# A change to a kernel

A Trainium2 kernel in raw Bass. Each change is traced through the code before it is run; then its result is given, and at the end why.

## The inputs

From the reference program:

~~~python
kernel_name = 'mk_adaln_d2_jaxref_r8_f7acf5'
~~~

The reference program's inputs, by name, type and shape:

~~~text
L0_attn_x: float32 [2, 1024, 256]
L0_attn_Wq: float32 [256, 256]
L0_attn_bq: float32 [256]
L0_attn_Wk: float32 [256, 256]
L0_attn_bk: float32 [256]
L0_attn_Wv: float32 [256, 256]
L0_attn_bv: float32 [256]
L0_ffn_gate_w: float32 [64, 256]
L0_ffn_gu_w: float32 [64, 128, 256]
L0_ffn_dp_w: float32 [64, 256, 64]
L0_ffn_sh_gate_w: float32 [64, 256]
L0_ffn_sh_up_w: float32 [64, 256]
L0_ffn_sh_down_w: float32 [256, 64]
L0_ffn_sh_gate1_w: float32 [1, 256]
L0_c: float32 [2, 256]
L0_wmod: float32 [256, 1536]
L1_attn_W_query: float32 [256, 256]
L1_attn_W_key: float32 [256, 256]
L1_attn_W_value: float32 [256, 256]
L1_attn_W_out: float32 [256, 256]
L1_attn_b_out: float32 [256]
L1_ffn_W_q: float32 [256, 128]
L1_ffn_keys: float32 [2, 64, 64]
L1_ffn_down_embed: float32 [512, 256]
L1_ffn_up_embed: float32 [512, 256]
L1_ffn_gate_w: float32 [256, 1024]
L1_ffn_up_w: float32 [256, 1024]
L1_ffn_down_w: float32 [1024, 256]
L1_c: float32 [2, 256]
L1_wmod: float32 [256, 1536]
~~~

## The kernel

This version passes the check below. Parts that the changes do not touch are left out, as marked.

~~~python
from contextlib import ExitStack
import concourse.bass as bass
from concourse import mybir
F32 = mybir.dt.float32
F32R = mybir.dt.float32r
BF16 = mybir.dt.bfloat16
U32 = mybir.dt.uint32
ALU = mybir.AluOpType
ACT = mybir.ActivationFunctionType
AX = mybir.AxisListType
P = 128
BATCH, SEQ, D = 2, 1024, 256
T = BATCH * SEQ
NT = T // P
TB = SEQ // P
KC = D // P
GW = 512
NG = T // GW
GB = SEQ // GW
EPS = 1e-5
E0, I0, TOPK = 64, 64, 8
PAIRS0 = E0 // 2 + 1
HEADS, HD = 16, 16
# ... lines 24 to 27 left out
SA, CA_, GA, SB_, CB, GB_ = range(6)
# ... lines 29 to 31 left out
C_ID, C_MS, C_MT, C_BLK, C_IOTA, C_RANK, C_SEL, C_SELR = 0, 128, 256, 384, 392, 456, 464, 976
C_N = 1104
def bc(ap, axis, n):
    v = ap.unsqueeze(axis)
    shape = list(v.shape)
    shape[axis] = n
    return v.to_broadcast(shape)
class Tick:
    def __init__(self, sem):
        self.sem, self.n = sem, 0
# ... lines 42 to 47 left out
def build(nc, a):
    ctx = ExitStack()
    held = []
    def sem(name):
        held.append(nc.alloc_semaphore(name=name))
        return held[-1]
# ... lines 54 to 57 left out
    def sb(stack, name, shape, dt=F32):
        return stack.enter_context(nc.sbuf_tensor(name, shape, dt))
    with ctx:
        wt_dram = nc.dram_tensor("router_weights_t", (2 * PAIRS0, T), F32, kind="Internal").ap()
        qk_dram = nc.dram_tensor("qk_parts", (2, 3, BATCH * D, SEQ), BF16, kind="Internal").ap()
        ctx_dram = nc.dram_tensor("context_t", (BATCH * HEADS * CXR, SEQ), F32, kind="Internal").ap()
        rz_dram = nc.dram_tensor("inverse_sums", (BATCH * HEADS, SEQ), F32, kind="Internal").ap()
        ps = ctx.enter_context(nc.psum_tensor("ps", [P, 8, GW], F32))
        consts = sb(ctx, "consts", [P, C_N])
# ... lines 67 to 70 left out
        h_lo = sb(ctx, "h_lo", [P, KC, T], F32R)
# ... lines 72 to 79 left out
        modc = sb(ctx, "modc", [P, 2, 12, BATCH])
        gtmp = sb(ctx, "gtmp", [P, 2, 2, 2, KC, BATCH])
# ... lines 82 to 89 left out
        def ln_pool(pool, ln, groups=range(NG)):
            for g in groups:
                pool.wait_ge(s_var, ln * NG + g + 1)
                nc.gpsimd.tensor_tensor(rstd[:, 4 * g:4 * g + 4], veps[:, 4 * g:4 * g + 4], half[:, 4 * g:4 * g + 4],
                                        ALU.pow).then_inc(s_rstd, 1)
        def ln_stats(g, link):
            for t in range(4 * g, 4 * g + 4):
                last = nc.vector.bn_stats(stats[:, t, :], x_tok[:, t, :])
            link(last)
            for t in range(4 * g, 4 * g + 4):
                last = nc.vector.bn_aggr(mv[:, t, :], stats[:, t, :])
            link(last)
            nc.vector.tensor_scalar(veps[:, 4 * g:4 * g + 4], mv[:, 4 * g:4 * g + 4, 1], EPS, None,
                                    ALU.add).then_inc(s_var, 1)
        def ln_rows(dve, g, ready, ln):
            dve.wait_ge(s_rstd, ln * NG + g + 1)
            for t in range(4 * g, 4 * g + 4):
                last = nc.vector.tensor_scalar(xn[:, t, :], x_tok[:, t, :], mv[:, t, 0:1], rstd[:, t:t + 1],
                                               ALU.subtract, ALU.mult)
            last.then_inc(ready, 1)
        def ln_transposes(g, bank):
            for c in range(KC):
                for j in range(4):
                    last = nc.tensor.transpose(ps[:, bank + c, j * P:(j + 1) * P],
                                               xn[:, 4 * g + j, c * P:(c + 1) * P], ident)
            return last
# ... lines 116 to 127 left out
        def low_h(pool, g, s_split):
            cols = slice(g * GW, (g + 1) * GW)
            pool.wait_ge(s_split, g + 1)
            return nc.gpsimd.tensor_tensor(h_lo[:, :, cols], h_t[:, :, cols], h_hi[:, :, cols].bitcast(F32),
                                           ALU.subtract)
        def chain(name, engine):
            tick = Tick(sem(name))
            def link(ins):
# ... lines 136 to 143 stand in the diff
            return last
        def guard(g, tmp, link):
            link(nc.vector.tensor_scalar(tmp[0], g, 0.0, 2.0, ALU.is_ge, ALU.mult))
# ... lines 147 to 161 stand in the diff
            wqkv = sb(st, "wqkv", [P, 3, KC, D])
            wq_hi = sb(st, "wqkv_hi", [P, 3, KC, D], F32R)
# ... lines 164 to 166 left out
            wmod = sb(st, "wmod", [P, KC, 6 * D])
# ... lines 168 to 174 left out
            probs_t = sb(st, "probs_t", [P, 2, SEQ])
            mx = sb(st, "mx", [P, NT])
            nmx = sb(st, "nmx", [P, NT])
            zs = sb(st, "zs", [P, NT])
# ... lines 179 to 186 stand in the diff
                 "a_wmod1")]
            s_proj, s_pev_a, s_pev_d, s_cb = [sem(n) for n in ("a_proj", "a_pev_act", "a_pev_dve", "a_cb")]
# ... lines 189 to 209 stand in the diff
                    nc.scalar.activation(csilu[:, :, :, :], cond[:, :, :, :], ACT.Silu).then_inc(s_csilu, 1)
                    act.wait_ge(s_wqkv, 48)
# ... lines 212 to 221 stand in the diff
                                                 bias=bqk[:, 0, m:m + 1]).then_inc(s_pev_a, 1)
                @block.vector
                def _(dve):
# ... lines 225 to 229 left out
                    dve.wait_ge(s_const, 16)
                    nc.vector.tensor_copy(cbf[:, :], consts[:, 0:384]).then_inc(s_cb, 1)
                    dve.wait_ge(s_x[0], 16)
                    ln_stats(0, link)
                    dve.wait_ge(s_x[1], 16)
                    ln_stats(1, link)
                    ln_rows(dve, 0, s_ln, 0)
# ... lines 237 to 243 stand in the diff
                            dve.wait_ge(s_x[g + 2], 16)
                            ln_stats(g + 2, link)
                        if g + 1 < NG:
                            ln_rows(dve, g + 1, s_ln, 0)
                        for m in range(KC):
                            dve.wait_ge(s_proj, 6 * g + 2 + m + 1)
                            nc.vector.tensor_scalar(kt[:, m, g * GW:(g + 1) * GW], ps[:, 4 + m, :],
                                                    bqk[:, 1, m:m + 1], None, ALU.add).then_inc(s_pev_d, 1)
                        for m in range(2):
                            dve.wait_ge(s_proj, 6 * g + 4 + m + 1)
# ... lines 254 to 259 stand in the diff
                    pool.wait_ge(s_half, 1)
                    ln_pool(pool, 0, range(2))
# ... lines 262 to 264 left out
                    for g in range(NG):
                        if g + 2 < NG:
                            ln_pool(pool, 0, (g + 2,))
                        low_h(pool, g, s_h).then_inc(s_hlo, 1)
# ... lines 269 to 276 stand in the diff
                            last = nc.tensor.matmul(ps[:, 1, b * D:(b + 1) * D], crep[:, b, k, :],
                                                    wmod[:, k, GA * D:(GA + 1) * D], start=k == 0, stop=k == KC - 1)
                    last.then_inc(s_modp, 1)
                    pe.wait_ge(s_modd, 1)
                    pe.wait_ge(s_const, 16)
                    pe.wait_ge(s_wqkv, 48)
                    pe.wait_ge(s_wlo, 1)
                    pe.wait_ge(s_ln, 1)
                    ln_transposes(0, 0).then_inc(s_lnt, 1)
                    for g in range(NG):
                        pe.wait_ge(s_h, g + 1)
                        for w in range(2):
                            for m in range(KC):
# ... lines 290 to 292 left out
                                for n, wt in enumerate((wq_hi, wq_lo)):
                                    for k in range(KC):
# ... lines 295 to 300 stand in the diff
                                for k in range(KC):
                                    last = nc.tensor.matmul(ps[:, 2 + 2 * w + m, :], wq_hi[:, w, k, m * P:(m + 1) * P],
# ... lines 303 to 311 stand in the diff
                            for i in range(2):
                                t = 4 * g + 2 * m + i
                                for n, (h, wt) in enumerate(((h_hi, wq_hi), (h_hi, wq_lo), (h_lo, wq_hi))):
                                    for k in range(KC):
                                        last = nc.tensor.matmul(ps[:, 6 + m, i * D:(i + 1) * D],
# ... lines 317 to 322 stand in the diff
            s_mod1 = sem("b_mod1")
            with nc.Block() as block:
                @block.sync
                def _(sp):
                    sp.dma_start(wmod[:, :, :], a["wmod1"].rearrange("(k p) n -> p k n", p=P)).then_inc(s_wmod1, 16)
                @block.tensor
                def _(pe):
                    def scores(t):
                        b, i = divmod(t, TB)
                        n = (i + 1) * P
                        if t >= 2:
                            pe.wait_ge(s_exp, t - 1)
# ... lines 335 to 358 left out
                    def values(t):
# ... lines 360 to 368 left out
                        last.then_inc(s_av, 1)
                    scores(0)
                    for t in range(NT):
                        if t + 1 < NT:
                            scores(t + 1)
                        if t:
# ... lines 375 to 381 stand in the diff
                @block.scalar
                def _(act):
                    for t in range(NT + 1):
                        if t < NT:
                            n = (t % TB + 1) * P
                            act.wait_ge(s_mx, t + 1)
                            if t >= 3:
                                act.wait_ge(s_pt, pt_count(t - 2) - 1)
                            nc.scalar.activation(probs[:, t % 3, 0:n],
                                                 ps[:, 2 * (t % 2):2 * (t % 2) + 2, :].rearrange("p a n -> p (a n)")[:, 0:n],
                                                 ACT.Exp, bias=nmx[:, t:t + 1], scale=D ** -0.5,
                                                 accum_out=zs[:, t:t + 1]).then_inc(s_exp, 1)
                        u = t - 1
                        if u in hi_blocks:
                            act.wait_ge(s_pt, pt_count(u) + 1)
                            if u >= 2:
                                act.wait_ge(s_av, u - 1)
# ... lines 399 to 401 left out
                def _(dve):
                    link = chain("b_dve", dve)
                    def output(u):
# ... lines 405 to 408 left out
                        nc.vector.tensor_tensor(x_tok[:, u, :], x_tok[:, u, :], att2[:, u % 2, :],
                                                ALU.add).then_inc(s_out, 1)
                    for t in range(NT + 1):
                        if t < NT:
# ... lines 413 to 417 left out
                            nc.vector.tensor_scalar(nmx[:, t:t + 1], mx[:, t:t + 1], -(D ** -0.5), None,
                                                    ALU.mult).then_inc(s_mx, 1)
                        if t >= 2:
                            output(t - 2)
                        if t >= 1:
# ... lines 423 to 425 left out
                            if u >= 2:
                                dve.wait_ge(s_av, u - 1)
# ... lines 428 to 436 stand in the diff
            E2 = E0 + 2
            gw = sb(st, "gate_w_t", [P, KC, E2])
            lg = sb(st, "logits", [P, NT, E2])
            lrep = sb(st, "lrep", [P, NT, E0])
            top = sb(st, "top", [P, NT, TOPK])
            ex = sb(st, "ex", [P, NT, E0])
            sel = sb(st, "sel", [P, NT, E0])
# ... lines 444 to 450 stand in the diff
            with nc.Block() as block:
                @block.sync
                def _(sp):
                    sp.dma_start(gw[:, :, :], a["gate0"].rearrange("(k p) e -> p k e", p=P)).then_inc(s_gw, 16)
                    for n, w in enumerate(("wq1", "wk1", "wv1")):
                        sp.dma_start(wqkv1[:, n], a[w].rearrange("(k p) n -> p k n", p=P)).then_inc(s_w1, 16)
# ... lines 457 to 463 stand in the diff
                        act.wait_ge(s_wtp, g + 1)
                        nc.scalar.copy(wt[:, g * GW:(g + 1) * GW], ps[0:E2, 6 + g % 2, :]).then_inc(s_wte, 1)
                    def exponentials(g):
                        act.wait_ge(s_exi, g + 1)
# ... lines 468 to 477 stand in the diff
                            .then_inc(s_lgc, 1)
# ... lines 479 to 489 left out
                def _(dve):
# ... lines 491 to 503 left out
                    def weigh(g):
# ... lines 505 to 511 left out
                        nc.vector.tensor_tensor(wts[:, ts, 0:E0], ex[:, ts, :], bc(zsum[:, ts], 2, E0),
                                                ALU.mult).then_inc(s_w, 1)
                    link(nc.vector.memset(wts[:, :, E0 + 1:E0 + 2], 0.0))
# ... lines 515 to 535 stand in the diff
                                            ALU.subtract)
                @block.tensor
                def _(pe):
# ... lines 539 to 547 left out
                    pe.wait_ge(s_ln, 1)
                    ln_transposes(0, 0).then_inc(s_lnt, 1)
                    for g in range(NG):
                        if g + 1 < NG:
                            pe.wait_ge(s_ln, g + 2)
# ... lines 553 to 569 left out
        def ffn(tag, layer, pairs, w_ap, weighted, side=None):
            with ExitStack() as st:
# ... lines 572 to 599 left out
                with nc.Block() as block:
                    @block.sync
                    def _(sp):
                        def load(b, q, slot):
                            fixed = isinstance(q, int)
                            first, rows_at = (q * P, q * 2) if fixed else (sp.snap(q * P), sp.snap(q * 2))
                            if not fixed or b or q >= 3:
                                sp.wait_ge(s_wlo, pairs_before(b, q) if fixed and q < 3 else
# ... lines 608 to 613 stand in the diff
                                        used = b * units
                                    sp.wait_ge(s_int, used)
                                rows = wt_dram[bass.ds(rows_at, 2), b * SEQ:(b + 1) * SEQ]
                                sp.dma_start(wbc[:, slot, :], bc(rows, 1, P // 2)).then_inc(wb_in[slot], 16)
# ... lines 618 to 626 left out
                    def _(pe):
                        def gate_up(b, u, s):
                            slot, g = s // 2, s % 2
                            cols = slice(b * SEQ + g * GW, b * SEQ + (g + 1) * GW)
# ... lines 631 to 642 left out
                        def down(b, u, s):
                            slot, g = s // 2, s % 2
                            fixed = isinstance(u, int)
# ... lines 646 to 688 left out
                    def _(act):
# ... lines 690 to 699 left out
                        def step(b, u, s):
                            if s % 2 == 0:
                                slot = (s // 2 + 1) % 3
# ... lines 703 to 813 left out
                                straight(b, u)
# ... lines 815 to 821 stand in the diff
        bo = sb(ctx, "bo", [P, KC])
        s_wo, s_z0, s_rz0, s_rst0, s_c0, s_rzb0 = [sem(f"f_{n}") for n in ("wo", "z0", "rz0", "rst0", "ctx0", "rzb0")]
        def load_sums(sp, b, ready):
            rows = ctx_dram.rearrange("(u r) n -> u r n", r=CXR)[b * HEADS:(b + 1) * HEADS, HD, :]
            sp.dma_start(z128[:, b, :], rows.rearrange("u (a n) -> u a n", a=P // HEADS)).then_inc(ready, 16)
        def load_context(sp, b, high, low, ready):
            rows = ctx_dram.rearrange("(u r) n -> u r n", r=CXR)
            for k in range(KC):
                u = b * HEADS + k * P // HD
                for dst, r in ((high, 0), (low, 32)):
                    sp.dma_start(dst[:, k, :], rows[u:u + P // HD, r:r + HD, :]).then_inc(ready, 16)
# ... lines 833 to 835 left out
        def spread_inverse(sp, b, dst, ready):
            for k in range(KC):
                u = b * HEADS + k * P // HD
                sp.dma_start(dst[:, k, :], bc(rz_dram[u:u + P // HD, :], 1, HD)).then_inc(ready, 16)
# ... lines 840 to 854 stand in the diff
            with nc.Block() as block:
                @block.sync
                def _(sp):
# ... lines 858 to 869 stand in the diff
                        act.wait_ge(s_lnt, g + 1)
                        ln_modulate(1, SA, CA_, g, 0)
                        high_h(1, SA, CA_, g, 0).then_inc(s_h, 1)
                    def second(j):
                        act.wait_ge(s_rest, j + 1)
# ... lines 875 to 880 stand in the diff
                                act.wait_ge(s_sts[j % 4], 48 * (j // 4))
                            nc.scalar.copy(part1[:, j % 4, :], ps[:, 2 + j % 4, :]).then_inc(s_p1, 1)
# ... lines 883 to 890 stand in the diff
                @block.vector
                def _(dve):
                    link = chain("e_dve", dve)
# ... lines 894 to 904 stand in the diff
                                dve.wait_ge(s_p3, j - 3)
                            nc.vector.tensor_tensor(rest[:, j % 4, :], ps[:, 2 + j % 4, :], part1[:, j % 4, :],
                                                    ALU.subtract).then_inc(s_rest, 1)
                        for t in range(4 * g, 4 * g + 4):
                            dve.wait_ge(s_vhi, t - t % 2 + 2)
                            last = nc.vector.tensor_tensor(v_tile(t)[:, :, 32:CXR], v_bank(t),
                                                           v_tile(t)[:, :, 0:HD].bitcast(F32), ALU.subtract)
                            if t % 2:
                                last.then_inc(s_v, 1)
# ... lines 914 to 932 stand in the diff
                    ln_transposes(0, 0).then_inc(s_lnt, 1)
                    for g in range(NG):
                        pe.wait_ge(s_h, g + 1)
                        for w in range(2):
                            for m in range(KC):
                                if g:
                                    pe.wait_ge(s_p1, 4 * (g - 1) + 2 * w + m + 1)
                                    pe.wait_ge(s_rest, 4 * (g - 1) + 2 * w + m + 1)
                                for n, wt in enumerate((wq_hi, wq_lo)):
                                    for k in range(KC):
# ... lines 943 to 948 stand in the diff
                                for k in range(KC):
                                    last = nc.tensor.matmul(ps[:, 2 + 2 * w + m, :], wq_hi[:, w, k, m * P:(m + 1) * P],
# ... lines 951 to 959 stand in the diff
                            for i in range(2):
                                t = 4 * g + 2 * m + i
                                for n, (h, wt) in enumerate(((h_hi, wq_hi), (h_hi, wq_lo), (h_lo, wq_hi))):
                                    for k in range(KC):
                                        last = nc.tensor.matmul(ps[:, 6 + m, i * D:(i + 1) * D],
                                                                h[:, k, t * P:(t + 1) * P], wt[:, 2, k, :],
                                                                start=n == 0 and k == 0, stop=n == 2 and k == KC - 1)
# ... lines 967 to 973 stand in the diff
            NTI = len(tiles)
# ... lines 975 to 977 left out
                     [(2, n - (NTI - EARLY))] if n >= NTI - EARLY else [] for n in range(NTI)]
# ... lines 979 to 998 stand in the diff
            def hi_count(u, n):
                own = [m for m in range(NTI) if (m in HI_DVE) == (n in HI_DVE)]
                return (s_hid if n in HI_DVE else s_hia), u * len(own) + (own.index(n) + 1)
# ... lines 1002 to 1007 left out
            def before(u, n, back):
                if n >= back:
                    return u, n - back
                return None if isinstance(u, int) and u == 0 else (u + (-1), n - back + NTI)
            with nc.Block() as block:
# ... lines 1013 to 1034 stand in the diff
                            load(it * 4 + (4 + s), s, it * (4 * NTI) + NTI * (1 + s))
                            store(it * 4 + (1 + s), (1 + s) % 2, it * 8 + 2 * (2 + s))
# ... lines 1037 to 1042 left out
                    for u in range(NU - 3, NU):
                        store(u, u % 2, 2 * u + 2)
                        if u == NU - 2:
                            sp.wait_ge(s_rz0, 1)
                            store_inverse(sp, 0, s_rst0)
                            sp.wait_ge(s_rst0, 16)
# ... lines 1049 to 1057 stand in the diff
                                continue
                            pool.wait_ge(*hi_count(u, n))
                            w = width(n)
                            nc.gpsimd.tensor_tensor(p_lo[:, n % RING, 0:w], ptile[:, n % RING, 0:w],
                                                    p_hi[:, n % RING, 0:w].bitcast(F32), ALU.subtract).then_inc(s_lop, 1)
# ... lines 1063 to 1068 left out
                def _(pe):
                    def s_item(w, u, sl, i):
                        half = (w * (TB + 1) + i) % 2
                        start = isinstance(u, int) and u == 0
                        if i < TB:
                            if i == 0:
                                pe.wait_ge(qk_in[sl], (u - sl) * (96 // 4) + 96)
# ... lines 1076 to 1112 left out
                    def av_tile(u, par, n):
                        g, j = tiles[n]
                        off = (max(4 * g, j) - 4 * g) * P
                        if n == 0:
                            pe.wait_ge(s_v, u + 1)
                        if j == 0 and not (isinstance(u, int) and u == 0):
                            pe.wait_ge(s_cx, u * 2 + (g - 1))
# ... lines 1120 to 1123 left out
                        last.then_inc(s_av, 1)
                    def unit(u, s):
                        for n in range(NTI):
                            st_tile(u, s % NS, n)
                            for v, i in ITEMS[n]:
                                if not isinstance(u, int) or u + v < NU:
                                    s_item((s + v) % 4, u + v, (s + v) % NS, i)
# ... lines 1131 to 1137 stand in the diff
                        s_item(1, 1, 1, i)
                    unit(0, 0)
# ... lines 1140 to 1147 left out
                def _(act):
                    def context(u, par, g):
                        act.wait_ge(s_av, u * NTI + (4 if g == 0 else NTI))
                        if g == 0 and not (isinstance(u, int) and u < 2):
                            act.wait_ge(s_cst[par], (u - par) * 8)
                        nc.scalar.copy(cx[:, par, g * GW:(g + 1) * GW], ps[0:CXR, 6 + g, :]).then_inc(s_cx, 1)
# ... lines 1154 to 1168 left out
                    def unit(u, s):
                        for n in range(NTI):
# ... lines 1171 to 1175 left out
                            nc.scalar.activation(ptile[:, n % RING, 0:w], ps[:, 4 + n % 2, 0:w], ACT.Exp,
                                                 scale=HD ** -0.5).then_inc(s_exp, 1)
# ... lines 1178 to 1192 left out
                    unit(NU - 1, 1)
                    high(NU - 1, NTI - 1)
# ... lines 1195 to 1201 stand in the diff
                        half = (w * (TB + 1) + i) % 2
                        k = (i + 1) * P
                        dve.wait_ge(s_si, u * (TB + 1) + (i + 1))
                        nc.vector.reduce_max(hmax[:, w % 2, i:i + 1],
                                             ps[:, 2 * half:2 * half + 2, :].rearrange("p a n -> p (a n)")[:, 0:k],
                                             AX.X).then_inc(s_mx, 1)
                    def link(ins, u, k):
                        ins.then_inc(s_dch, 1)
                        dve.wait_ge(s_dch, u * 3 + (1 + k + 1))
                    def minus_max(w, u):
                        m = hmax[:, w % 2, :]
                        parts = [mparts[:, KR + n * TB:KR + (n + 1) * TB] for n in range(3)]
                        dve.wait_ge(s_mx, u * TB + TB)
                        if not (isinstance(u, int) and u == 0):
                            dve.wait_ge(s_row, u)
# ... lines 1217 to 1275 left out
        with ExitStack() as keep:
# ... lines 1277 to 1280 left out
            with ExitStack() as mid:
                rt = sb(mid, "rt", [P, NT, 2, NKEY])
                with ExitStack() as st:
# ... lines 1284 to 1292 left out
                    s_w, s_emb, s_z, s_rz, s_rst, s_c, s_bg, s_o, s_gate, s_tr, s_add, s_cs, s_cn, s_ln, s_lnt, \
                        s_h, s_hhi, s_q, s_qe, s_r, s_rea, s_red = [sem(f"g_{n}") for n in
# ... lines 1295 to 1474 left out
                    def link(ins):
                        routing.inc(ins)
                        dve.wait_ge(routing.sem, routing.n)
# ... lines 1478 to 1546 left out
            with ExitStack() as st:
# ... lines 1548 to 1565 left out
                with nc.Block() as block:
# ... lines 1567 to 1608 left out
                    def _(dve):
                        link = chain("j_dve", dve)
                        nc.vector.tensor_copy(sel[:, :], consts[:, C_SEL:C_SEL + SELW]).then_inc(s_selr, 1)
                        for n in range(NT // 2):
                            cols = slice(n * 256, (n + 1) * 256)
# ... lines 1614 to 1622 left out
                        for j in range(units):
                            g, e = divmod(j, NE)
                            cols = slice(g * GW, (g + 1) * GW)
# ... lines 1626 to 1643 left out
                        def add(g):
# ... lines 1645 to 1665 left out
                    def _(pe):
# ... lines 1667 to 1681 left out
                        for j in range(units):
                            g, e = divmod(j, NE)
                            cols = slice(g * GW, (g + 1) * GW)
# ... lines 1685 to 1790 left out
~~~

## The check

Each version is built for the chip and then run in the instruction-level simulator with its race detector on. The run must end, and the outputs must be finite and agree with the reference within bounds. A version can fail by a data race, a semaphore race, a deadlock, NaN or inf, wrong values, a read of memory that it has not written, or a refusal by the build. The simulator fills memory that was never written with NaN and refuses most reads of bytes that still belong to an earlier tile.

## Change 1, to the kernel above

~~~diff
--- before.py
+++ after.py
@@ -136,8 +136,8 @@
                 tick.inc(ins)
                 engine.wait_ge(tick.sem, tick.n)
             return link
-        def mod_columns(layer, wmod, out):
-            for j in range(12):
+        def mod_columns(layer, wmod, out, chunks):
+            for j in chunks:
                 for k in range(KC):
                     last = nc.tensor.matmul(out[:, 2 * j:2 * j + 2], wmod[:, k, j * P:(j + 1) * P],
                                             csilu[:, layer, k, :], start=k == 0, stop=k == KC - 1)
@@ -147,15 +147,12 @@
             link(nc.vector.scalar_tensor_tensor(tmp[1], g, -1.0, g, ALU.mult, ALU.max))
             link(nc.vector.tensor_scalar(tmp[1], tmp[1], 0.25, None, ALU.max))
             link(nc.vector.scalar_tensor_tensor(g, tmp[0], -1.0, tmp[1], ALU.add, ALU.mult))
-        def mod_finish(layer, link, src):
-            m = modc[:, layer, :, :]
-            link(nc.vector.tensor_copy(m, src.rearrange("p (j b) -> p j b", b=BATCH)))
-            for n, which in enumerate((GA, GB_)):
-                guard(m[:, which * KC:(which + 1) * KC, :],
-                      (gtmp[:, layer, n, 0], gtmp[:, layer, n, 1]), link)
-            for which in (CA_, CB):
-                part = m[:, which * KC:(which + 1) * KC, :]
-                last = nc.vector.tensor_scalar(part, part, 1.0, None, ALU.add)
+        def mod_finish(layer, link, src, parts):
+            for part in parts:
+                m = modc[:, layer, 6 * part:6 * part + 6, :]
+                link(nc.vector.tensor_copy(m, src[:, 12 * part:12 * part + 12].rearrange("p (j b) -> p j b", b=BATCH)))
+                guard(m[:, 4:6, :], (gtmp[:, layer, part, 0], gtmp[:, layer, part, 1]), link)
+                last = nc.vector.tensor_scalar(m[:, 2:4, :], m[:, 2:4, :], 1.0, None, ALU.add)
             return last
         kept = len(held)
         with ExitStack() as st:
@@ -179,8 +176,9 @@
             rz = sb(st, "rz", [P, NT])
             att = sb(st, "att", [P, 2, D])
             att2 = sb(st, "att2", [P, 2, D])
-            s_const, s_cond, s_wmod, s_wqkv, s_bias = [sem(n) for n in
-                ("a_const", "a_cond", "a_wmod", "a_wqkv", "a_bias")]
+            s_const, s_cond, s_wqkv, s_bias, s_consts = [sem(n) for n in
+                ("a_const", "a_cond", "a_wqkv", "a_bias", "a_consts")]
+            s_wmods = [sem("a_wmod_att"), sem("a_wmod_ffn")]
             s_x = [sem(f"a_x{g}") for g in range(NG)]
             s_csilu, s_crep, s_modp, s_modd, s_ln, s_lnt, s_h, s_hlo, s_whi, s_wlo, s_wmod1 = [sem(n) for n in
                 ("a_csilu", "a_crep", "a_modp", "a_modd", "a_ln", "a_lnt", "a_h", "a_h_lo", "a_whi", "a_wlo",
@@ -189,21 +187,27 @@
             with nc.Block() as block:
                 @block.sync
                 def _(sp):
+                    def load_mod(n):
+                        cols = slice(n * 3 * D, (n + 1) * 3 * D)
+                        sp.dma_start(wmod[:, :, cols], a["wmod0"].rearrange("(k p) n -> p k n", p=P)[:, :, cols])\
+                            .then_inc(s_wmods[n], 16)
                     sp.dma_start(cond[:, :, :, :], a["cond"]).then_inc(s_cond, 16)
                     for g in range(NG):
                         sp.dma_start(x_tok[:, 4 * g:4 * g + 4, :],
                                      a["x"].rearrange("b (t p) d -> p (b t) d", p=P)[:, 4 * g:4 * g + 4, :])\
                             .then_inc(s_x[g], 16)
                         if g == 0:
-                            sp.dma_start(wmod[:, :, :], a["wmod0"].rearrange("(k p) n -> p k n", p=P))\
-                                .then_inc(s_wmod, 16)
-                            sp.dma_start(consts[:, :], a["consts"]).then_inc(s_const, 16)
+                            load_mod(0)
+                            sp.dma_start(consts[:, 0:C_BLK], a["consts"][:, 0:C_BLK]).then_inc(s_const, 16)
                             for n, w in enumerate(("wq0", "wk0", "wv0")):
                                 sp.dma_start(wqkv[:, n], a[w].rearrange("(k p) n -> p k n", p=P))\
                                     .then_inc(s_wqkv, 16)
                             sp.dma_start(bqk[:, 0, :], a["bq0"]).then_inc(s_bias, 16)
                             sp.dma_start(bqk[:, 1, :], a["bk0"]).then_inc(s_bias, 16)
                             sp.dma_start(bv[:, :], a["bv0"].unsqueeze(0).to_broadcast([P, D])).then_inc(s_bias, 16)
+                    load_mod(1)
+                    sp.dma_start(consts[:, C_BLK:], a["consts"][:, C_BLK:]).then_inc(s_consts, 16)
+                    sp.wait_ge(s_consts, 16)
                 @block.scalar
                 def _(act):
                     act.wait_ge(s_cond, 16)
@@ -212,10 +216,14 @@
                     nc.scalar.copy(wq_hi[:, :, :, :], wqkv[:, :, :, :]).then_inc(s_whi, 1)
                     act.wait_ge(s_modd, 1)
                     act.wait_ge(s_bias, 48)
-                    for g in range(NG):
+                    def modulate(g):
                         act.wait_ge(s_lnt, g + 1)
                         ln_modulate(0, SA, CA_, g, 0)
                         high_h(0, SA, CA_, g, 0).then_inc(s_h, 1)
+                    modulate(0)
+                    for g in range(NG):
+                        if g + 1 < NG:
+                            modulate(g + 1)
                         for m in range(KC):
                             act.wait_ge(s_proj, 6 * g + m + 1)
                             nc.scalar.activation(qt[:, m, g * GW:(g + 1) * GW], ps[:, 2 + m, :], ACT.Identity,
@@ -237,7 +245,7 @@
                     dve.wait_ge(s_modp, 1)
                     link(nc.vector.tensor_copy(ga[:, :, :], ps[:, 1, :].rearrange("p (b d) -> p b d", b=BATCH)))
                     guard(ga[:, :, :], (gat[:, 0], gat[:, 1]), link)
-                    mod_finish(0, link, ps[:, 0, 0:24]).then_inc(s_modd, 1)
+                    mod_finish(0, link, ps[:, 0, 0:24], (0,)).then_inc(s_modd, 1)
                     dve.wait_ge(s_bias, 48)
                     for g in range(NG):
                         if g + 2 < NG:
@@ -254,6 +262,8 @@
                             nc.vector.tensor_copy(vtok[:, 4 * g + 2 * m:4 * g + 2 * m + 2, :],
                                                   ps[:, 6 + m, :].rearrange("p (t d) -> p t d", t=2))\
                                 .then_inc(s_pev_d, 1)
+                    dve.wait_ge(s_modp, 2)
+                    mod_finish(0, link, ps[:, 0, 0:24], (1,))
                 @block.gpsimd
                 def _(pool):
                     nc.gpsimd.memset(half[:, :], -0.5).then_inc(s_half, 1)
@@ -269,8 +279,8 @@
                 @block.tensor
                 def _(pe):
                     pe.wait_ge(s_csilu, 1)
-                    pe.wait_ge(s_wmod, 16)
-                    mod_columns(0, wmod, ps[:, 0, 0:24])
+                    pe.wait_ge(s_wmods[0], 16)
+                    mod_columns(0, wmod, ps[:, 0, 0:24], range(6))
                     pe.wait_ge(s_crep, 1)
                     for b in range(BATCH):
                         for k in range(KC):
@@ -295,6 +305,9 @@
                                         nc.tensor.matmul(ps[:, 2 + 2 * w + m, :], wt[:, w, k, m * P:(m + 1) * P],
                                                          h_hi[:, k, g * GW:(g + 1) * GW],
                                                          start=n == 0 and k == 0, stop=False)
+                        if g + 1 < NG:
+                            pe.wait_ge(s_ln, g + 2)
+                            ln_transposes(g + 1, 0).then_inc(s_lnt, 1)
                         pe.wait_ge(s_hlo, g + 1)
                         for w in range(2):
                             for m in range(KC):
@@ -303,9 +316,6 @@
                                                             h_lo[:, k, g * GW:(g + 1) * GW],
                                                             start=False, stop=k == KC - 1)
                                 last.then_inc(s_proj, 1)
-                        if g + 1 < NG:
-                            pe.wait_ge(s_ln, g + 2)
-                            ln_transposes(g + 1, 0).then_inc(s_lnt, 1)
                         for m in range(2):
                             if g:
                                 pe.wait_ge(s_pev_d, 4 * (g - 1) + 2 + m + 1)
@@ -317,6 +327,8 @@
                                                                 h[:, k, t * P:(t + 1) * P], wt[:, 2, k, :],
                                                                 start=n == 0 and k == 0, stop=n == 2 and k == KC - 1)
                             last.then_inc(s_proj, 1)
+                    pe.wait_ge(s_wmods[1], 16)
+                    mod_columns(0, wmod, ps[:, 0, 0:24], range(6, 12)).then_inc(s_modp, 1)
             s_sc, s_mx, s_exp, s_pt, s_ptd, s_pta, s_av, s_out = [sem(n) for n in
                 ("b_scores", "b_max", "b_exp", "b_pt", "b_pt_dve", "b_pt_act", "b_av", "b_out")]
             hi_blocks = [t for t in range(NT) if t % TB >= 4]
@@ -375,7 +387,7 @@
                             values(t - 1)
                         transposes(t)
                     pe.wait_ge(s_wmod1, 16)
-                    mod_columns(1, wmod, ps[:, 0, 0:24]).then_inc(s_mod1, 1)
+                    mod_columns(1, wmod, ps[:, 0, 0:24], range(12)).then_inc(s_mod1, 1)
                     values(NT - 1)
                 def pt_count(t):
                     return t + len([u for u in hi_blocks if u < t]) + 1
@@ -428,9 +440,11 @@
                             nc.vector.tensor_copy(probs_t[:, u % 2, 0:n], ps[:, 4, 0:n]).then_inc(s_ptd, 1)
                             link(nc.vector.reciprocal(rz[:, u:u + 1], zs[:, u:u + 1]))
                     dve.wait_ge(s_mod1, 1)
-                    mod_finish(1, link, ps[:, 0, 0:24])
+                    mod_finish(1, link, ps[:, 0, 0:24], (0, 1))
                     output(NT - 1)
         wqkv1 = sb(ctx, "wqkv1", [P, 3, KC, D])
+        rzb0 = sb(ctx, "rzb0", [P, KC, SEQ])
+        wt = rzb0[:, :, :].rearrange("p k n -> p (k n)")[0:E0 + 2, :]
         wq1_hi = sb(ctx, "wqkv1_hi", [P, 3, KC, D], F32R)
         wq1_lo = sb(ctx, "wqkv1_lo", [P, 3, KC, D], F32R)
         with ExitStack() as st:
@@ -444,7 +458,6 @@
             wts = sb(st, "wts", [P, NT, E2])
             zsum = sb(st, "zsum", [P, NT])
             esg = sb(st, "esg", [P, NT])
-            wt = sb(st, "w_t", [E2, T])
             s_gw, s_ln, s_lnt, s_hhi, s_lg, s_lgc, s_exi, s_exd, s_w, s_wtp, s_wte, s_wst, s_w1, s_w1hi, s_h = \
                 [sem(f"c_{n}") for n in ("gw", "ln", "lnt", "h_hi", "lg", "lgc", "exin", "exd", "w", "wtp", "wte",
                                          "wst", "w1", "w1hi", "h")]
@@ -457,7 +470,6 @@
                     for g in range(NG):
                         sp.wait_ge(s_wte, g + 1)
                         sp.dma_start(wt_dram[:, g * GW:(g + 1) * GW], wt[:, g * GW:(g + 1) * GW]).then_inc(s_wst, 16)
-                    sp.wait_ge(s_wst, 16 * NG)
                 @block.scalar
                 def _(act):
                     def weights_out(g):
@@ -468,10 +480,14 @@
                         nc.scalar.activation(ex[:, 4 * g:4 * g + 4, :], ex[:, 4 * g:4 * g + 4, :], ACT.Exp)
                         nc.scalar.activation(esg[:, 4 * g:4 * g + 4], lg[:, 4 * g:4 * g + 4, E0], ACT.Exp,
                                              scale=-1.0).then_inc(s_exd, 1)
-                    for g in range(NG):
+                    def modulate(g):
                         act.wait_ge(s_lnt, g + 1)
                         ln_modulate(0, SB_, CB, g, 2 * (g % 2)).then_inc(s_h, 1)
                         high_h(0, SB_, CB, g, 2 * (g % 2)).then_inc(s_hhi, 1)
+                    modulate(0)
+                    for g in range(NG):
+                        if g + 1 < NG:
+                            modulate(g + 1)
                         act.wait_ge(s_lg, g + 1)
                         nc.scalar.copy(lg[:, 4 * g:4 * g + 4, :],
                                        ps[:, 4 + g % 2, 0:4 * E2].rearrange("p (t e) -> p t e", t=4))\
@@ -515,21 +531,23 @@
                     ln_stats(0, link)
                     ln_stats(1, link)
                     ln_rows(dve, 0, s_ln, 1)
+                    ln_stats(2, link)
+                    ln_rows(dve, 1, s_ln, 1)
                     for g in range(NG):
+                        if g + 3 < NG:
+                            ln_stats(g + 3, link)
                         if g + 2 < NG:
-                            ln_stats(g + 2, link)
-                        if g + 1 < NG:
-                            ln_rows(dve, g + 1, s_ln, 1)
+                            ln_rows(dve, g + 2, s_ln, 1)
                         if g:
                             weigh(g - 1)
                         choose(g)
                     weigh(NG - 1)
                 @block.gpsimd
                 def _(pool):
-                    ln_pool(pool, 1, range(2))
+                    ln_pool(pool, 1, range(3))
                     for g in range(NG):
-                        if g + 2 < NG:
-                            ln_pool(pool, 1, (g + 2,))
+                        if g + 3 < NG:
+                            ln_pool(pool, 1, (g + 3,))
                         low_h(pool, g, s_hhi)
                     pool.wait_ge(s_w1hi, 1)
                     nc.gpsimd.tensor_tensor(wq1_lo[:, :, :, :], wqkv1[:, :, :, :], wq1_hi[:, :, :, :].bitcast(F32),
@@ -608,6 +626,8 @@
                                            q + (b * pairs - 2))
                             sp.dma_start(raw[:, slot, :], w_ap[bass.ds(first, P), :]).then_inc(raw_in[slot], 16)
                             if weighted:
+                                if fixed and b == 0 and q == 0:
+                                    sp.wait_ge(s_wst, 16 * NG)
                                 if not fixed or b or q >= 3:
                                     used = q * 2 + (b * units - 4)
                                     if fixed and b and q < 3:
@@ -815,7 +835,6 @@
         ffn("d", 0, PAIRS0, a["moe"], True)
         recycle(kept)
         cxt0, cxl0 = h_t[:, :, SEQ:], h_t[:, :, 0:SEQ]
-        rzb0 = sb(ctx, "rzb0", [P, KC, SEQ])
         z128 = sb(ctx, "z128", [P, BATCH, P])
         rz128 = sb(ctx, "rz128", [P, BATCH, P])
         wo = sb(ctx, "wo", [P, KC, D])
@@ -840,15 +859,25 @@
         with ExitStack() as vst_:
           vs = sb(vst_, "v_halves", [P, BATCH * HEADS, TB, CXR], F32R)
           ones = sb(vst_, "ones", [P, BATCH * HEADS * TB])
+          NS = 4
+          qs = sb(vst_, "qs", [P, NS, SEQ], BF16)
+          ks = sb(vst_, "ks", [P, NS, SEQ], BF16)
+          mparts = sb(vst_, "mparts", [P, P], BF16)
+          part1, part2, part3 = [sb(vst_, f"part{n}", [P, 4, GW], BF16) for n in (1, 2, 3)]
+          qk_in = [sem(f"f_qk{i}") for i in range(NS)]
+          s_sts = [sem(f"e_st{i}") for i in range(4)]
+          def load_qk(sp, row, slot):
+              for r, n in ((0, 3), (3 * HD, 2), (5 * HD, 1)):
+                  sp.dma_start(qs[r:r + n * HD, slot, :],
+                               qk_dram[0, 0:n, bass.ds(row, HD), :]).then_inc(qk_in[slot], 16)
+                  sp.dma_start(ks[r:r + n * HD, slot, :],
+                               bc(qk_dram[1, 3 - n, bass.ds(row, HD), :], 0, n)).then_inc(qk_in[slot], 16)
           with ExitStack() as st:
-            part1 = sb(st, "part1", [P, 4, GW], BF16)
-            part2 = sb(st, "part2", [P, 4, GW], BF16)
-            part3 = sb(st, "part3", [P, 4, GW], BF16)
             rest = sb(st, "rest", [P, 4, GW])
             wq_hi, wq_lo = wq1_hi, wq1_lo
-            s_ln, s_lnt, s_h, s_hlo, s_proj, s_p1, s_rest, s_p2, s_p3, s_vhi, s_v, s_gap = [sem(f"e_{n}") for n in
-                ("ln", "lnt", "h", "h_lo", "proj", "p1", "rest", "p2", "p3", "vhi", "v", "gap")]
-            s_sts = [sem(f"e_st{i}") for i in range(4)]
+            s_ln, s_lnt, s_h, s_hlo, s_proj, s_p1, s_rest, s_p2, s_p3, s_vhi, s_v, s_fill = [sem(f"e_{n}") for n in
+                ("ln", "lnt", "h", "h_lo", "proj", "p1", "rest", "p2", "p3", "vhi", "v", "fill")]
+            gap = vs[:, :, :, HD:32].rearrange("p u t d -> p (u t) d")
             NJ = 4 * NG
             v_tile = lambda t: vs[:, (t // TB) * HEADS:(t // TB + 1) * HEADS, t % TB, :]
             v_bank = lambda t: ps[:, 6 + (t % 4) // 2, (t % 2) * D:(t % 2 + 1) * D].rearrange("p (h d) -> p h d", h=HEADS)
@@ -858,12 +887,16 @@
                     for j in range(NJ):
                         g, w, m = j // 4, (j // 2) % 2, j % 2
                         b, col = g // GB, (g % GB) * GW
+                        if j == 12:
+                            for i in range(4):
+                                sp.wait_ge(s_sts[i], 48 * 2)
+                            sp.wait_ge(s_fill, 1)
+                            for u in range(NS):
+                                load_qk(sp, u * HD, u)
                         sp.wait_ge(s_p3, j + 1)
                         for n, part in enumerate((part1, part2, part3)):
                             sp.dma_start(qk_dram[w, n, b * D + m * P:b * D + (m + 1) * P, col:col + GW],
                                          part[:, j % 4, :]).then_inc(s_sts[j % 4], 16)
-                    for i in range(4):
-                        sp.wait_ge(s_sts[i], 48 * (NJ // 4))
                 @block.scalar
                 def _(act):
                     def modulate(g):
@@ -875,6 +908,8 @@
                         nc.scalar.copy(part2[:, j % 4, :], rest[:, j % 4, :]).then_inc(s_p2, 1)
                     modulate(0)
                     for g in range(NG):
+                        if g + 1 < NG:
+                            modulate(g + 1)
                         for j in range(4 * g, 4 * g + 4):
                             act.wait_ge(s_proj, 6 * g + j % 4 + 1)
                             if j >= 4:
@@ -883,8 +918,6 @@
                             if j % 4:
                                 second(j - 1)
                         second(4 * g + 3)
-                        if g + 1 < NG:
-                            modulate(g + 1)
                         for t in range(4 * g, 4 * g + 4):
                             act.wait_ge(s_proj, 6 * g + 4 + (t % 4) // 2 + 1)
                             nc.scalar.copy(v_tile(t)[:, :, 0:HD], v_bank(t)).then_inc(s_vhi, 1)
@@ -894,11 +927,16 @@
                     ln_stats(0, link)
                     ln_stats(1, link)
                     ln_rows(dve, 0, s_ln, 2)
+                    ln_rows(dve, 1, s_ln, 2)
+                    nc.vector.memset(ks[:, :, :], 1.0)
+                    nc.vector.memset(qs[:, :, :], 0.0).then_inc(s_fill, 1)
+                    link(nc.vector.memset(ones[:, :], 1.0))
+                    nc.vector.memset(gap.bitcast(F32)[:, :, 1:], 0.0)
+                    nc.vector.tensor_copy(gap[:, :, 0], ones[:, :])
                     for g in range(NG):
                         if g + 2 < NG:
                             ln_stats(g + 2, link)
-                        if g + 1 < NG:
-                            ln_rows(dve, g + 1, s_ln, 2)
+                            ln_rows(dve, g + 2, s_ln, 2)
                         for j in range(4 * g, 4 * g + 4):
                             dve.wait_ge(s_p1, j + 1)
                             if j >= 4:
@@ -914,19 +952,17 @@
                 @block.gpsimd
                 def _(pool):
                     ln_pool(pool, 2, range(2))
-                    gap = vs[:, :, :, HD:32].rearrange("p u t d -> p (u t) d")
+                    low_h(pool, 0, s_h).then_inc(s_hlo, 1)
                     for g in range(NG):
                         if g + 2 < NG:
                             ln_pool(pool, 2, (g + 2,))
-                        low_h(pool, g, s_h).then_inc(s_hlo, 1)
+                        if g + 1 < NG:
+                            low_h(pool, g + 1, s_h).then_inc(s_hlo, 1)
                         for j in range(4 * g, 4 * g + 4):
                             pool.wait_ge(s_p2, j + 1)
                             nc.gpsimd.tensor_tensor(part3[:, j % 4, :], rest[:, j % 4, :], part2[:, j % 4, :],
                                                     ALU.subtract).then_inc(s_p3, 1)
-                    nc.gpsimd.memset(gap.bitcast(F32), 0.0).then_inc(s_gap, 1)
-                    nc.gpsimd.memset(ones[:, :], 1.0).then_inc(s_gap, 1)
-                    pool.wait_ge(s_gap, 2)
-                    nc.gpsimd.tensor_copy(gap[:, :, 0], ones[:, :])
+                    nc.gpsimd.memset(mparts[:, :], 0.0)
                 @block.tensor
                 def _(pe):
                     pe.wait_ge(s_ln, 1)
@@ -943,6 +979,9 @@
                                         nc.tensor.matmul(ps[:, 2 + 2 * w + m, :], wt[:, w, k, m * P:(m + 1) * P],
                                                          h_hi[:, k, g * GW:(g + 1) * GW],
                                                          start=n == 0 and k == 0, stop=False)
+                        if g + 1 < NG:
+                            pe.wait_ge(s_ln, g + 2)
+                            ln_transposes(g + 1, 0).then_inc(s_lnt, 1)
                         pe.wait_ge(s_hlo, g + 1)
                         for w in range(2):
                             for m in range(KC):
@@ -951,9 +990,6 @@
                                                             h_lo[:, k, g * GW:(g + 1) * GW],
                                                             start=False, stop=k == KC - 1)
                                 last.then_inc(s_proj, 1)
-                        if g + 1 < NG:
-                            pe.wait_ge(s_ln, g + 2)
-                            ln_transposes(g + 1, 0).then_inc(s_lnt, 1)
                         for m in range(2):
                             if g:
                                 pe.wait_ge(s_v, 2 * (g - 1) + m + 1)
@@ -967,7 +1003,6 @@
                             last.then_inc(s_proj, 1)
           with ExitStack() as st:
             NU = BATCH * HEADS
-            NS = 4
             KR = 6 * HD
             KM = KR + 3 * TB
             tiles = [(0, j) for j in range(4)] + [(1, j) for j in range(8)]
@@ -979,20 +1014,16 @@
             LAG = 5
             HI_DVE = (1, 4, 7, 10)
             LO_DVE = (2, 5, 8)
-            qs = sb(st, "qs", [P, NS, SEQ], BF16)
-            ks = sb(st, "ks", [P, NS, SEQ], BF16)
             vnow = sb(st, "v_now", [P, 2, TB, CXR], F32R)
             ptile = xn[:, :, :].rearrange("p (r a) d -> p r (a d)", a=2)
             p_hi = h_hi[:, :, :].rearrange("p k (r n) -> p (k r) n", n=GW)
             p_lo = h_lo[:, :, :].rearrange("p k (r n) -> p (k r) n", n=GW)
             hmax = sb(st, "hmax", [P, 2, TB])
             hrest = sb(st, "hrest", [P, TB])
-            mparts = sb(st, "mparts", [P, P], BF16)
             blk = sb(st, "blk", [P, TB], BF16)
             cx = sb(st, "cx", [CXR, 2, SEQ])
-            qk_in = [sem(f"f_qk{i}") for i in range(NS)]
-            s_init, s_v, s_si, s_mx, s_mp, s_row, s_st, s_exp, s_av, s_cx, s_hia, s_hid, s_lop, s_lod, s_dch = [
-                sem(f"f_{n}") for n in ("init", "v", "s", "mx", "mp", "row", "st", "exp", "av", "cx", "hi_act",
+            s_v, s_si, s_mx, s_mp, s_row, s_st, s_exp, s_av, s_cx, s_hia, s_hid, s_lop, s_lod, s_dch = [
+                sem(f"f_{n}") for n in ("v", "s", "mx", "mp", "row", "st", "exp", "av", "cx", "hi_act",
                                         "hi_dve", "lo_pool", "lo_dve", "dve")]
             s_cst = [sem("f_cst0"), sem("f_cst1")]
             s_seen = sem("f_seen")
@@ -1013,22 +1044,16 @@
                 @block.sync
                 def _(sp):
                     def load(u, slot, used):
-                        row = u * HD if isinstance(u, int) else sp.snap(u * HD)
-                        if used is not None:
-                            sp.wait_ge(s_st, used)
-                        for r, n in ((0, 3), (3 * HD, 2), (5 * HD, 1)):
-                            sp.dma_start(qs[r:r + n * HD, slot, :],
-                                         qk_dram[0, 0:n, bass.ds(row, HD), :]).then_inc(qk_in[slot], 16)
-                            sp.dma_start(ks[r:r + n * HD, slot, :],
-                                         bc(qk_dram[1, 3 - n, bass.ds(row, HD), :], 0, n)).then_inc(qk_in[slot], 16)
+                        row = sp.snap(u * HD)
+                        sp.wait_ge(s_st, used)
+                        load_qk(sp, row, slot)
                     def store(u, par, count):
                         row = u * CXR if isinstance(u, int) else sp.snap(u * CXR)
                         sp.wait_ge(s_cx, count)
                         sp.sem_inc(s_seen, 1)
                         sp.dma_start(ctx_dram[bass.ds(row, CXR), :], cx[:, par, :]).then_inc(s_cst[par], 16)
-                    sp.wait_ge(s_init, 2)
-                    for u in range(4):
-                        load(u, u, None)
+                    for i in range(4):
+                        sp.wait_ge(s_sts[i], 48 * NG)
                     store(0, 0, 2)
                     with sp.Fori(0, (NU - 4) // 4) as it:
                         for s in range(4):
@@ -1049,9 +1074,6 @@
                             spread_inverse(sp, 0, rzb0, s_rzb0)
                 @block.gpsimd
                 def _(pool):
-                    nc.gpsimd.memset(ks[:, :, :], 1.0).then_inc(s_init, 1)
-                    nc.gpsimd.memset(qs[:, :, :], 0.0).then_inc(s_init, 1)
-                    nc.gpsimd.memset(mparts[:, :], 0.0).then_inc(s_init, 1)
                     def lows(u):
                         for n in range(NTI):
                             if n in LO_DVE:
@@ -1131,7 +1153,6 @@
                             at = before(u, n, LAG)
                             if at:
                                 av_tile(at[0], s % 2 if n >= LAG else (s + 1) % 2, at[1])
-                    pe.wait_ge(s_init, 3)
                     for i in range(TB + 1):
                         s_item(0, 0, 0, i)
                     for i in range(EARLY):
@@ -1195,7 +1216,6 @@
                     context(NU - 1, 1, 1)
                 @block.vector
                 def _(dve):
-                    dve.wait_ge(s_init, 3)
                     nc.vector.tensor_copy(blk[:, :], consts[:, C_BLK:C_BLK + TB]).then_inc(s_dch, 1)
                     dve.wait_ge(s_dch, 1)
                     def maxima(w, u, i):
~~~

### Trace

1. The hunks in order.
- `mod_columns` takes `chunks`; `mod_finish` takes `parts` and touches `modc`, `gtmp` and PSUM bank 0.
- Block a: `s_wmod` becomes `s_wmods[0..1]`, `wmod` and `consts` load in two pieces, and `s_consts` is new. ACT runs `modulate(g+1)` before evacuating group g. PE transposes g+1 before the `h_lo` matmuls. A late `mod_columns(range(6, 12))` is added.
- Block b: argument changes only.
- Block c: `wt` becomes a view of `rzb0`, now allocated early. The closing wait on `s_wst` moves into `ffn`. `modulate` and the layernorm run one group further ahead.
- `ffn`: a wait on `s_wst`.
- Block e: `qs`, `ks`, `mparts` and the three parts move to `vst_`. Fills other than that of `mparts` move to DVE, first loads go at `j == 12`, and the final store wait moves to f.
- Block f: `s_init` disappears, and `load` keeps only its register form.

2. Does the modulation split cover the same columns? The order is SA, CA, GA, SB, CB, GB with two chunks each. Part 0 holds j 0..5: `m[:, 2:4]` is CA and `m[:, 4:6]` is GA. Part 1 holds j 6..11: CB and GB. `src[:, 12*part:12*part+12]` is six chunks by two batches. `gtmp[:, layer, part, 0]` is [P, 2, 2], matching `m[:, 4:6]`. The copy is linked before later readers. The arithmetic agrees.

3. Are the loaded pieces enough? `load_mod(0)` brings columns 0..767. `range(6)` reads 0..767, and the GA matmul reads 512..767. The late chunk waits `s_wmods[1]` at 16 and reads 768..1535. The `consts` copy needs 0:384 and `ident` needs 0:128, both under `s_const`; C_BLK is 384. The rest lands before SP leaves, by `sp.wait_ge(s_consts, 16)`. Whether left-out lines of block a read later columns is not printed.

4. Can banks 0 and 1 collide in block a? Transposes of g+1 overwrite what `modulate(g)` read, but PE passed `pe.wait_ge(s_h, g + 1)` at the top of the trip, and that increment sits on `high_h(g)`, ScalarE being strict FIFO. At g = 0, PE also waited `s_modd`. The late `mod_columns` writes bank 0 after trip g = 3 waited `s_h` at 4, so `modulate(3)` is finished. DVE reads bank 0 the second time only after `s_modp` reaches 2, and PE alone raises it, in order. The PSUM page's `first_mm` clearing harms nothing: each two-column group finishes before the next starts.

5. Does the new ACT order in block a form a cycle? Trip 0: `modulate(1)` needs `s_lnt` 2, hence `s_ln` 2, which DVE gives before it waits for any `s_proj`. PE then needs `s_hlo` 1, from Pool after `s_h` 1. Trip 1: PE's high matmuls wait for evacuations of group 0, which ACT (`qt`) does before `modulate(2)` and DVE (`kt`) in its trip 0. In trip 3 there is no further modulation. No loop of waits arises.

6. Block c layernorm. DVE: stats 0, 1, rows 0, stats 2, rows 1. Pool's `range(3)` therefore meets `s_var` 5, 6, 7 in turn. Trip 0: stats 3, then rows 2 on rstd 7, already given. Pool trip 0 does group 3 before `low_h(0)`. Trip 1: rows 3 on rstd 8. `xn` has one slot per token, so running ahead overwrites nothing. ACT's `modulate(g+1)` needs the transposes of g+1; the printed `pe.wait_ge(s_ln, g + 2)` stands first in PE's trip g, but lines 553 to 569, holding those transposes and their bank waits, are left out.

7. `wt` as a view: `rzb0` is [128, 2, 1024], flattened to 2048 columns, rows 0:66, matching T. The removed `s_wst` wait let stores finish before block c ended. Now they may run on; is their source reused? `rzb0` lives in `ctx`, and its next printed writer is `spread_inverse` in f. The `wt_dram` reader is `wbc`, after `sp.wait_ge(s_wst, 16 * NG)` for b = 0, q = 0. Four stores give 64, so only full completion passes, as the DMA page requires. Later loads follow on the same SP queue. The calls to `load` are left out; the wait rests on (0, 0) being first.

8. Block e order. DVE: stats 0, 1, rows 0, 1, fills, then trip 0 stats 2 and rows 2. Rows 2 needs Pool's `ln_pool(2)`, which follows `low_h(0)`, which needs `s_h` 1; PE and ACT reach that from rows 0 alone. Pool trip 0 then waits `s_h` 2 for `low_h(1)`: ACT's `modulate(1)` heads trip 0, and PE's second transposes follow the high matmuls, so it arrives. Trip 1: rows 3 needs Pool past part3 of j = 3, hence `s_p2` 4, hence DVE's rest 4, given in trip 0. PE's low matmuls of g = 1 need `s_hlo` 2, given in Pool trip 0. The middle trip closes, and g = 3 has no lookahead.

9. Fills. `ks` and `qs` are memset on DVE, the increment on the second. VectorE is strict FIFO and, by the DVE page, the next operation starts after the pipe empties, so the second's completion covers the first. SP waits `s_fill` before loading rows 0..95. In `gap`, columns 1.. are zeroed and column 0 is copied from `ones`, whose memset is linked; the two writes are disjoint from each other and from ACT's 0:16 and DVE's 32:48. `mparts` is filled by Pool before the block ends, and f alone uses it.

10. Early loads at `j == 12`: which stores must have landed? Rows 0..63 belong to b = 0, m = 0, columns 0..1023, so stores j ≤ 7. Each slot gets 48 per store; rounds 0 and 1 give 96. Could round 2 help meet the 96? No: stores 8..11 follow `s_p3`, which follows ACT's `act.wait_ge(s_sts[j % 4], 48 * (j // 4))` at 96. So 96 means rounds 0 and 1 have all landed.

11. Block f. `load_qk` gives 6 × 16 = 96 per slot, matching PE's `qk_in` wait. Loop loads run u = 4..31, after `s_sts` reaches 192 = 48 × 4, all stores. In-flight buffers stay in `vst_`. The removed `s_init` waits guarded fills that now precede the block boundary or `s_fill`.

12. Space in f, in bytes. Visible persistent: consts 4416, x_tok and xn 32768, three h tensors 49152, wqkv1 and halves 18432, rzb0 8192, z128, rz128, wo, bo 4104, modc and gtmp 320, statistics and cbf roughly 1500: about 118900. Block f, taking CXR as 48: vs 49152, ones 1024, qs and ks 16384, mparts 256, parts 12288, vnow 3072, cx 8192, small 112: 90480. The sum, near 209400, stays under about 208 KiB, narrowly; some allocations are left out. `ffn` also carries 8 KiB more, and its total cannot be formed.

13. Weighing: no ordering fault survived. The riskiest new access is the early `load_qk` reading `qk_dram`, closed by `sp.wait_ge(s_sts[i], 48 * 2)` with ACT's matching wait. Residual risk is SBUF space, then left-out PE lines in c. The forecast is a pass.

Verdict before the run: it passes the check (chance of passing: 77 in 100).

### Result

The version passed the check.

## Why change 1 passed

A near version failed with a data race:

~~~text
RaceCondition: Single-core race (core 0)
WRITE(v_now) without proper synchronization with prior op READ(part1) that updates e_st0 to 160, but this WRITE only waited on e_st0 >= 144 since its last clear or decrement (16 increments before that are not counted). The prior op is SDMA packets on HWDGE queue of SP (qSPDynamicHW) engines 0,1,2,3,4,5,6,7,8,9,10,11,12,13,14,15 (#216 on engine 0).
Prior Instruction I-3152 :  SP DMACopy wait:S[e_p3]>=13 out=[dt.bfloat16@qk_parts_set+262656:[[1024, 128], [1, 512]]] in=[dt.bfloat16@part1_set:[[2048, 128], [1, 512]]] queue=qSPDynamicHW mode=Copy oob_is_err=True cce_op=AluOpType.bypass single_packet=False ant_dge_precooked=True  update:S[e_st0]+=16
[cut]
~~~

From that version to this one:

~~~diff
--- before.py
+++ after.py
@@ -864,4 +864,5 @@
           ks = sb(vst_, "ks", [P, NS, SEQ], BF16)
           mparts = sb(vst_, "mparts", [P, P], BF16)
+          part1, part2, part3 = [sb(vst_, f"part{n}", [P, 4, GW], BF16) for n in (1, 2, 3)]
           qk_in = [sem(f"f_qk{i}") for i in range(NS)]
           s_sts = [sem(f"e_st{i}") for i in range(4)]
@@ -873,7 +874,4 @@
                                bc(qk_dram[1, 3 - n, bass.ds(row, HD), :], 0, n)).then_inc(qk_in[slot], 16)
           with ExitStack() as st:
-            part1 = sb(st, "part1", [P, 4, GW], BF16)
-            part2 = sb(st, "part2", [P, 4, GW], BF16)
-            part3 = sb(st, "part3", [P, 4, GW], BF16)
             rest = sb(st, "rest", [P, 4, GW])
             wq_hi, wq_lo = wq1_hi, wq1_lo
~~~

The change removes block e's closing waits on `s_sts`. SP now waits `sp.wait_ge(s_sts[i], 48 * NG)`, that is 192, only inside block f. The last waits inside e are ACT's `48 * (j // 4)`, at most 144 for j = 12 to 15, so the stores of those four j can still be reading `part1`, `part2` and `part3` when f begins.

This is safe because `part1, part2, part3 = [sb(vst_, ...)]` lives in `vst_`, which stays open through f, so no tile of f gets those bytes.

The near version allocated them in e's inner `st`, which closes before f opens its own and allocates `v_now`. Its message fits. I-3152 waits `e_p3>=13`, so it is j = 12, and its output offset 262656 = 256 × 1024 + 512 is b = 1, column 512. It raises `e_st0` from 144 to 160, while the write of `v_now` had only waited for 144. Only the allocation lines differ. The writer of `v_now` is not printed.

`rest` may stay in `st`, since in the printed lines no DMA reads it. The deciding rule, that a DMA's source may still be in use so long as nothing shows the DMA complete, as a wait for its full completion count does, comes from the message and agrees with the DMA page.

The trace in hindsight. Step 11 decided it, in one clause: "In-flight buffers stay in `vst_`". It named neither the parts nor the stores of j = 12 to 15, and step 13 ranked the early `load_qk` as riskiest instead.

Step 9 gives a reason that is too wide in "the next operation starts after the pipe empties, so the second's completion covers the first": the Vector page says that a next op that is not held starts earlier; the conclusion rests on VectorE being strict FIFO. The simulator accepted the single `s_fill` increment; the chip is not run.

The result settles the space doubt of step 12 and, for the simulator, the left-out lines on which steps 3, 5, 6 and 7 leaned. Steps 9 and 12 assumed CXR = 48, whose definition is not printed.

To carry over. When a block's final wait for outgoing DMAs moves into the next block, check that every source tile of those DMAs is allocated in a scope that outlives the moved wait, since a later block's tile can otherwise take its bytes.
